# Start-up of the LSTM kernel: loading of Wh, order of the first projection copy, and the TensorE warm-up matmuls

A Trainium2 kernel in raw Bass, reviewed for correctness before it was run.

## The reference

~~~python
import numpy as np
import jax
import jax.numpy as jnp
def _softmax(x, axis=-1):
    return jax.nn.softmax(x, axis=axis)
def _gelu(x):
    return jax.nn.gelu(x, approximate=True)
def _silu(x):
    return jax.nn.silu(x)
def _sigmoid(x):
    return jax.nn.sigmoid(x)
def _layernorm(x, axis=-1, eps=1e-05):
    m = jnp.mean(x, axis=axis, keepdims=True)
    v = jnp.var(x, axis=axis, keepdims=True)
    return (x - m) / jnp.sqrt(v + eps)
def _scatter_add(tgt, idx, src, axis=0):
    return tgt.at[idx].add(src)
def _segment_sum(src, seg, n):
    return jax.ops.segment_sum(src, seg, n)
kernel_name = 'mk_cond_resid_d1_seqx_r4_b29770'
def setup_inputs(seed: int=0):
    np.random.seed(seed)
    _w = jnp.asarray
    def _rec_inputs():
        import jax
        import jax.numpy as jnp
        _rk = jax.random.key(seed)
        x = -0.000125 + 0.9999 * jax.random.normal(jax.random.fold_in(_rk, 1), (8, 256, 256), jnp.float32)
        _lenS = 256 - jax.random.randint(jax.random.fold_in(_rk, 7), (8,), 0, max(1, 256 // 4) + 1, jnp.int32)
        _lenS2 = 256 - jax.random.randint(jax.random.fold_in(_rk, 8), (8,), 0, max(1, 256 // 4) + 1, jnp.int32)
        cond_1024 = -0.00493535 + 1.00056 * jax.random.normal(jax.random.fold_in(_rk, 11), (8, 256), jnp.float32)
        return (x, cond_1024)
    x, cond_1024 = _rec_inputs()
    def _L0_cond_setup():
        import jax, jax.numpy as jnp
        import numpy as np
        def _lstm(x, h0, Wx, Wh, b):
            H = h0.shape[1]
            xW = jnp.einsum('ntd,dk->ntk', x, Wx) + b
            c0 = jnp.zeros_like(h0)
            def step(carry, xw_t):
                prev_h, prev_c = carry
                a = xw_t + prev_h @ Wh
                i = jax.nn.sigmoid(a[:, :H])
                f = jax.nn.sigmoid(a[:, H:2 * H])
                o = jax.nn.sigmoid(a[:, 2 * H:3 * H])
                g = jnp.tanh(a[:, 3 * H:])
                next_c = f * prev_c + i * g
                next_h = o * jnp.tanh(next_c)
                return ((next_h, next_c), next_h)
            _, hs = jax.lax.scan(step, (h0, c0), jnp.swapaxes(xW, 0, 1))
            return jnp.swapaxes(hs, 0, 1)
        key = jax.random.key(seed)
        k_x, k_h0, k_wx, k_wh = jax.random.split(key, 4)
        N, T, D, H = (64, 128, 256, 256)
        x = jax.random.normal(k_x, (N, T, D), dtype=jnp.float32)
        h0 = jax.random.normal(k_h0, (N, H), dtype=jnp.float32)
        Wx = jax.random.normal(k_wx, (D, 4 * H), dtype=jnp.float32) / jnp.sqrt(jnp.float32(D))
        Wh = jax.random.normal(k_wh, (H, 4 * H), dtype=jnp.float32) / jnp.sqrt(jnp.float32(H))
        b = jnp.zeros((4 * H,), dtype=jnp.float32)
        return {'x': x, 'h0': h0, 'Wx': Wx, 'Wh': Wh, 'b': b}
    _L0_cond_all = _L0_cond_setup()
    _L0_cond_in = {k: v for k, v in _L0_cond_all.items() if k in ('Wx', 'Wh', 'b')}
    del _L0_cond_all
    return {'x': x, 'cond_1024': cond_1024, 'L0_cond_Wx': _L0_cond_in['Wx'], 'L0_cond_Wh': _L0_cond_in['Wh'], 'L0_cond_b': _L0_cond_in['b']}
def reference(x, cond_1024, L0_cond_Wx, L0_cond_Wh, L0_cond_b):
    import jax
    import jax.numpy as jnp
    def _L0_cond_ref(x, h0, Wx, Wh, b):
        import jax, jax.numpy as jnp
        import numpy as np
        def _lstm(x, h0, Wx, Wh, b):
            H = h0.shape[1]
            xW = jnp.einsum('ntd,dk->ntk', x, Wx) + b
            c0 = jnp.zeros_like(h0)
            def step(carry, xw_t):
                prev_h, prev_c = carry
                a = xw_t + prev_h @ Wh
                i = jax.nn.sigmoid(a[:, :H])
                f = jax.nn.sigmoid(a[:, H:2 * H])
                o = jax.nn.sigmoid(a[:, 2 * H:3 * H])
                g = jnp.tanh(a[:, 3 * H:])
                next_c = f * prev_c + i * g
                next_h = o * jnp.tanh(next_c)
                return ((next_h, next_c), next_h)
            _, hs = jax.lax.scan(step, (h0, c0), jnp.swapaxes(xW, 0, 1))
            return jnp.swapaxes(hs, 0, 1)
        return _lstm(x, h0, Wx, Wh, b)
    x = x + _L0_cond_ref(x, cond_1024, L0_cond_Wx, L0_cond_Wh, L0_cond_b)
    return x
_drawn_inputs = setup_inputs
def setup_inputs(seed=0):
    import zlib
    import numpy as np
    out = dict(_drawn_inputs(seed))
    spreads = {'L0_cond_b': (0.0, 0.1)}
    factors = {'cond_1024': 4.727}
    for name, (base, spread) in spreads.items():
        noise = np.random.default_rng([zlib.crc32(name.encode()), seed]).standard_normal(out[name].shape)
        drawn = base * np.exp(spread * noise) if base else spread * noise
        out[name] = jnp.asarray(drawn.astype(out[name].dtype))
    for name, factor in factors.items():
        out[name] = (out[name] * factor).astype(out[name].dtype)
    return out
~~~

## The kernel before

This version passed the check below.

~~~python
from contextlib import ExitStack
import concourse.bass as bass
from concourse import mybir
F32 = mybir.dt.float32
ALU = mybir.AluOpType
ACT = mybir.ActivationFunctionType
def lstm_residual_kernel(nc, x, cond, Wx, Wh, b, out):
    N, T, D = x.shape
    HID = cond.shape[1]
    P = 128
    NG = 4
    U = 32
    NQ = P // U
    NC = HID // P
    COLS = NG * NC * U
    IFG = 3 * U
    PARTS = [slice(0, IFG), slice(IFG, 2 * IFG), slice(2 * IFG, COLS)]
    GATE_AT = [0, U, 2 * IFG, 2 * U]
    GATE_STEP = [IFG, IFG, U, IFG]
    BLOCK = 8
    NBLK = T // BLOCK
    ROWS = N * BLOCK
    assert D == HID and NC == 2 and NC * ROWS == P and T % BLOCK == 0
    x_blocks = x.rearrange("n (k t) d -> k n t d", t=BLOCK)
    x_quads = x.rearrange("n (k t) (g j) -> k g n t j", t=BLOCK, g=NQ)
    out_quads = out.rearrange("n (k t) (g j) -> k g n t j", t=BLOCK, g=NQ)
    with ExitStack() as ctx:
        def sb(name, shape, dt=F32):
            return ctx.enter_context(nc.sbuf_tensor(name, shape, dt))
        def pb(name):
            return ctx.enter_context(nc.psum_tensor(name, [P, 512], F32))
        def sem(name):
            return ctx.enter_context(nc.semaphore(name))
        wx_in = sb("wx_in", [P, NC, NG * HID])
        wh_in = sb("wh_in", [P, NC, NG * HID])
        wx = sb("wx", [P, NC, NQ, COLS])
        wh = sb("wh", [P, NC, NQ, COLS])
        b_all = sb("b_all", [P, NG, 4 * U])
        bias = sb("bias", [P, 2, COLS])
        ident = sb("ident", [P, P])
        pick = sb("pick", [P, BLOCK, 2, N])
        x_rows = sb("x_rows", [ROWS, D])
        xT = sb("xT", [P, NC, ROWS])
        xproj = sb("xproj", [P, 2, COLS])
        h_rows = sb("h_rows", [P, BLOCK, NC, U])
        h0_rows = sb("h0_rows", [P, NC, U])
        hT = sb("hT", [P, NC, U])
        xy = sb("xy", [P, BLOCK, NC, U])
        gates = sb("gates", [P, 2, NC, 4 * U])
        tanh_o = sb("tanh_o", [P, NC, U])
        products = sb("products", [P, NC, 2 * U])
        tanh_c = sb("tanh_c", [P, NC, U])
        gates_ps = [[pb(f"gates_ps{k}{part}") for part in range(len(PARTS))] for k in range(2)]
        proj_ps = pb("proj_ps")
        xT_ps = pb("xT_ps")
        def c_ps(s, c):
            return gates_ps[s % 2][c][:, IFG:IFG + U]
        wx_loaded = [sem(f"wx_loaded{c}") for c in range(NC)]
        wh_loaded = sem("wh_loaded")
        b_loaded = sem("b_loaded")
        h0_loaded = sem("h0_loaded")
        x_loaded = sem("x_loaded")
        xy_loaded = sem("xy_loaded")
        y_stored = sem("y_stored")
        zeros_set = sem("zeros_set")
        ps_zeroed = sem("ps_zeroed")
        ident_set = sem("ident_set")
        pick_set = sem("pick_set")
        wx_scaled = sem("wx_scaled")
        wh_scaled = sem("wh_scaled")
        bias_set = sem("bias_set")
        h0_scaled = sem("h0_scaled")
        x_turned = sem("x_turned")
        xT_ready = sem("xT_ready")
        proj_done = sem("proj_done")
        proj_ready = sem("proj_ready")
        injected = sem("injected")
        ifg_done = [sem(f"ifg_done{c}") for c in range(NC)]
        o_done = sem("o_done")
        tanh_done = [sem(f"tanh_done{c}") for c in range(NC)]
        products_done = [sem(f"products_done{c}") for c in range(NC)]
        c_kept = sem("c_kept")
        c_ready = [sem(f"c_ready{c}") for c in range(NC)]
        tanh_c_done = [sem(f"tanh_c_done{c}") for c in range(NC)]
        h_rows_done = [sem(f"h_rows_done{c}") for c in range(NC)]
        hT_ready = [sem(f"hT_ready{c}") for c in range(NC)]
        y_ready = sem("y_ready")
        block = ctx.enter_context(nc.Block())
        @block.sync
        def _(sp):
            def load_x(k):
                sp.dma_start(x_rows[:, :], x_blocks[k]).then_inc(x_loaded, 16)
            def load_xy(k):
                for g in range(NQ):
                    sp.dma_start(xy[U * g:U * g + N, :, :, :].rearrange("p t c u -> p t (c u)"),
                                 x_quads[k, g]).then_inc(xy_loaded, 16)
            def store_y(k):
                sp.wait_ge(y_ready, 2 * k + 2)
                for g in range(NQ):
                    sp.dma_start(out_quads[k, g],
                                 xy[U * g:U * g + N, :, :, :].rearrange("p t c u -> p t (c u)")).then_inc(y_stored, 16)
            load_x(0)
            for g in range(NQ):
                sp.dma_start(wh_in[U * g:U * (g + 1), :, :],
                             Wh[2 * U * g:2 * U * (g + 1), :].rearrange("(c u) k -> u c k", c=NC)).then_inc(wh_loaded, 16)
            for hi in range(2):
                sp.dma_start(b_all[ROWS * hi:ROWS * (hi + 1), :, :],
                             b.rearrange("(q h j) -> h q j", q=NG, h=2)[hi].partition_broadcast(ROWS)).then_inc(b_loaded, 16)
            sp.wait_ge(zeros_set, 3)
            for g in range(NQ):
                sp.dma_start(h0_rows[U * g:U * g + N, :, :].rearrange("p c u -> p (c u)"),
                             cond[:, 2 * U * g:2 * U * (g + 1)]).then_inc(h0_loaded, 16)
            load_xy(0)
            for k in (1, 2):
                sp.wait_ge(x_turned, k)
                load_x(k)
            def swap_xy(k):
                store_y(k)
                sp.wait_ge(y_stored, 16 * NQ * (k + 1))
                load_xy(k + 1)
            with sp.Fori(0, NBLK - 3) as k:
                swap_xy(k)
                sp.wait_ge(x_turned, k + 3)
                load_x(k + 3)
            with sp.Fori(NBLK - 3, NBLK - 1) as k:
                swap_xy(k)
            store_y(NBLK - 1)
            sp.wait_ge(y_stored, 16 * NQ * NBLK)
        @block.gpsimd
        def _(pool):
            nc.gpsimd.memset(ident[:, :], 0.0).then_inc(ident_set, 1)
            pool.wait_ge(ident_set, 1)
            nc.gpsimd.affine_select(out=ident[:, :], in_=ident[:, :], compare_op=ALU.not_equal, fill=1.0,
                                    base=0, pattern=[[-1, P]], channel_multiplier=1).then_inc(ident_set, 1)
            pool.wait_ge(ident_set, 2)
            for hi in range(2):
                nc.gpsimd.tensor_copy(pick[:, :, hi, :],
                                      ident[:, ROWS * hi:ROWS * (hi + 1)].rearrange("p (n t) -> p t n", n=N)
                                      ).then_inc(pick_set, 1)
        def gate_columns(w, q):
            a, d = GATE_AT[q], GATE_STEP[q]
            if d == U:
                return w[..., a:a + 2 * U].rearrange("... (c u) -> ... c u", c=NC)
            return w[..., 0:NC * d].rearrange("... (c d) -> ... c d", c=NC)[..., a:a + U]
        def scaled(w_out, w_in, c, q):
            return (gate_columns(w_out[:, c, :, :], q),
                    w_in[:, c, HID * q:HID * (q + 1)].rearrange("p (g c u) -> p g c u", g=NQ, c=NC))
        WX_BY_ACT = [(1, 0), (1, 1)]
        WH_BY_ACT = [(1, 0), (1, 1), (1, 2)]
        WX_SCALE = [0.5, 0.5, 0.5, 1.0]
        WH_SCALE = [0.25, 0.25, 0.25, 0.5]
        @block.scalar
        def _(act):
            for c in range(NC):
                act.dma_start(wx_in[:, c, :], Wx[P * c:P * (c + 1), :]).then_inc(wx_loaded[c], 16)
            def copy_xT(k):
                act.wait_ge(x_turned, k + 1)
                nc.scalar.copy(xT[:, :, :], xT_ps[:, 0:NC * ROWS].rearrange("p (c r) -> p c r", c=NC)
                               ).then_inc(xT_ready, 1)
            act.wait_ge(wx_loaded[1], 16)
            for c, q in WX_BY_ACT:
                nc.scalar.mul(*scaled(wx, wx_in, c, q), WX_SCALE[q]).then_inc(wx_scaled, 1)
            act.wait_ge(wh_loaded, 16 * NQ)
            for c, q in WH_BY_ACT:
                nc.scalar.mul(*scaled(wh, wh_in, c, q), WH_SCALE[q]).then_inc(wh_scaled, 1)
            def step(k, s):
                t = BLOCK * k + s
                for c in range(NC):
                    act.wait_ge(ifg_done[c], t + 1)
                    nc.scalar.activation(gates[:, s % 2, c, 0:IFG], gates_ps[s % 2][c][:, 0:IFG],
                                         ACT.Tanh).then_inc(tanh_done[c], 1)
                act.wait_ge(o_done, t + 1)
                nc.scalar.activation(tanh_o[:, :, :], gates_ps[s % 2][2][:, 0:NC * U].rearrange("p (c u) -> p c u", c=NC),
                                     ACT.Tanh)
                for c in range(NC):
                    act.wait_ge(c_ready[c], t + 1)
                    nc.scalar.activation(tanh_c[:, c, :], c_ps(s, c), ACT.Tanh, scale=0.5).then_inc(tanh_c_done[c], 1)
            copy_xT(1)
            with act.Fori(0, NBLK - 2) as k:
                for s in range(BLOCK):
                    if s == BLOCK - 1:
                        copy_xT(k + 2)
                    step(k, s)
            with act.Fori(NBLK - 2, NBLK) as k:
                for s in range(BLOCK):
                    step(k, s)
        @block.vector
        def _(dve):
            def copy_proj(k, gg):
                nc.vector.tensor_tensor(xproj[:, gg, :], proj_ps[:, COLS * gg:COLS * (gg + 1)], bias[:, gg, :],
                                        ALU.add).then_inc(proj_ready, 1)
            def add_x(k, part):
                steps_of = slice(BLOCK // 2 * part, BLOCK // 2 * (part + 1))
                xv = xy[:, steps_of, :, :].rearrange("p t c u -> p (t c u)")
                nc.vector.scalar_tensor_tensor(out=xv, in0=h_rows[:, steps_of, :, :].rearrange("p t c u -> p (t c u)"),
                                               scalar=0.5, in1=xv, op0=ALU.mult, op1=ALU.add).then_inc(y_ready, 1)
            def add_up(c, to):
                return nc.vector.scalar_tensor_tensor(out=to, in0=products[:, c, U:2 * U], scalar=0.5,
                                                      in1=products[:, c, 0:U], op0=ALU.mult, op1=ALU.add)
            def step(k, s):
                t = BLOCK * k + s
                def multiply(c):
                    G = gates[:, s % 2, c, :]
                    dve.wait_ge(tanh_done[c], t + 1)
                    nc.vector.scalar_tensor_tensor(out=products[:, c, :], in0=G[:, 0:2 * U], scalar=1.0,
                                                   in1=G[:, 2 * U:4 * U], op0=ALU.add, op1=ALU.mult
                                                   ).then_inc(products_done[c], 1)
                def new_c(c):
                    dve.wait_ge(products_done[c], t + 1)
                    add_up(c, c_ps(s, c)).then_inc(c_ready[c], 1)
                def keep_c(c):
                    add_up(c, gates[:, (s + 1) % 2, c, 3 * U:4 * U]).then_inc(c_kept, 1)
                def hidden(c):
                    dve.wait_ge(tanh_c_done[c], t + 1)
                    nc.vector.scalar_tensor_tensor(out=h_rows[:, s, c, :], in0=tanh_o[:, c, :], scalar=1.0,
                                                   in1=tanh_c[:, c, :], op0=ALU.add, op1=ALU.mult
                                                   ).then_inc(h_rows_done[c], 1)
                def turn(c):
                    dve.wait_ge(h_rows_done[c], t + 1)
                    nc.vector.transpose(hT[:, c, :], h_rows[:, s, c, :]).then_inc(hT_ready[c], 1)
                multiply(0)
                new_c(0)
                multiply(1)
                keep_c(0)
                new_c(1)
                hidden(0)
                keep_c(1)
                turn(0)
                hidden(1)
                turn(1)
            def steps(k, last=False):
                for s in range(BLOCK):
                    step(k, s)
                    if s == BLOCK // 2:
                        dve.wait_ge(xy_loaded, 16 * NQ * (k + 1))
                        add_x(k, 0)
                    if s == BLOCK - 2 and not last:
                        dve.wait_ge(proj_done, k + 2)
                        dve.wait_ge(injected, BLOCK * (k + 1))
                        copy_proj(k + 1, 0)
                        copy_proj(k + 1, 1)
                    if s == BLOCK - 1:
                        dve.wait_ge(h_rows_done[1], BLOCK * (k + 1))
                        add_x(k, 1)
            nc.vector.memset(h0_rows[:, :, :], 0.0).then_inc(zeros_set, 1)
            nc.vector.memset(xy[:, :, :, :], 0.0).then_inc(zeros_set, 1)
            nc.vector.memset(gates[:, 0, :, 3 * U:4 * U], 0.0).then_inc(zeros_set, 1)
            for k in range(2):
                for bank in gates_ps[k]:
                    nc.vector.memset(bank[:, 0:IFG], 0.0).then_inc(ps_zeroed, 1)
            dve.wait_ge(x_turned, 1)
            nc.vector.tensor_copy(xT[:, :, :], xT_ps[:, 0:NC * ROWS].rearrange("p (c r) -> p c r", c=NC)
                                  ).then_inc(xT_ready, 1)
            def scale_rest(w_out, w_in, c, factors, others, done):
                for q in range(NG):
                    if (c, q) not in others:
                        nc.vector.tensor_scalar(*scaled(w_out, w_in, c, q), factors[q], None, ALU.mult).then_inc(done, 1)
            for c in range(NC):
                dve.wait_ge(wx_loaded[c], 16)
                scale_rest(wx, wx_in, c, WX_SCALE, WX_BY_ACT, wx_scaled)
            dve.wait_ge(b_loaded, 32)
            for hi in range(2):
                part = slice(ROWS * hi, ROWS * (hi + 1))
                for q in range(NG):
                    nc.vector.tensor_scalar(gate_columns(bias[part, :, :], q),
                                            b_all[part, q, :].rearrange("p (g c u) -> p g c u", g=2, c=NC),
                                            WX_SCALE[q], None, ALU.mult).then_inc(bias_set, 1)
            dve.wait_ge(h0_loaded, 16 * NQ)
            nc.vector.tensor_scalar(h0_rows[:, :, :], h0_rows[:, :, :], 2.0, None, ALU.mult).then_inc(h0_scaled, 1)
            dve.wait_ge(h0_scaled, 1)
            for c in range(NC):
                nc.vector.transpose(hT[:, c, :], h0_rows[:, c, :]).then_inc(hT_ready[c], 1)
            dve.wait_ge(wh_loaded, 16 * NQ)
            for c in range(NC):
                scale_rest(wh, wh_in, c, WH_SCALE, WH_BY_ACT, wh_scaled)
            dve.wait_ge(bias_set, 2 * NG)
            dve.wait_ge(proj_done, 1)
            copy_proj(0, 0)
            copy_proj(0, 1)
            dve.wait_ge(zeros_set, 3)
            with dve.Fori(0, NBLK - 1) as k:
                steps(k)
            steps(NBLK - 1, last=True)
        @block.tensor
        def _(pe):
            def turn_x():
                for c in range(NC):
                    last = nc.tensor.transpose(xT_ps[:, c * ROWS:(c + 1) * ROWS], x_rows[:, c * P:(c + 1) * P],
                                               ident[0:ROWS, 0:ROWS])
                last.then_inc(x_turned, 1)
            PIECES = [(gg, at, c) for gg in range(2) for at in (0, COLS // 2) for c in range(NC)]
            assert len(PIECES) == BLOCK
            def project(piece):
                gg, at, c = PIECES[piece]
                for hi in range(2):
                    last = nc.tensor.matmul(proj_ps[ROWS * hi:ROWS * (hi + 1), COLS * gg + at:COLS * gg + at + COLS // 2],
                                            xT[:, c, :], wx[:, c, 2 * hi + gg, at:at + COLS // 2],
                                            start=(piece == 0), stop=(c == NC - 1), skip_group_check=True)
                if piece == BLOCK - 1:
                    last.then_inc(proj_done, 1)
            def bank(s, g, part, a, z):
                return gates_ps[s % 2][part][U * g:U * g + N, a:z]
            def inject(s):
                for part, cols in enumerate(PARTS):
                    for g in range(NQ):
                        last = nc.tensor.matmul(bank(s, g, part, 0, cols.stop - cols.start), pick[:, s, g // 2, :], xproj[:, g % 2, cols],
                                                start=True, stop=False, skip_group_check=True)
                last.then_inc(injected, 1)
            def recur(s, c, part, a=0, z=None):
                at = PARTS[part].start
                z = z or PARTS[part].stop - at
                for g in range(NQ):
                    last = nc.tensor.matmul(bank(s, g, part, a, z), hT[:, c, 0:N], wh[:, c, g, at + a:at + z],
                                            start=False, stop=(c == NC - 1), skip_group_check=True)
                return last
            def steps(k, ahead):
                for s in range(BLOCK):
                    t = BLOCK * k + s
                    pe.wait_ge(hT_ready[0], t + 1)
                    recur(s, 0, 0)
                    recur(s, 0, 1, 0, IFG // 2)
                    pe.wait_ge(hT_ready[1], t + 1)
                    recur(s, 1, 0).then_inc(ifg_done[0], 1)
                    recur(s, 0, 1, IFG // 2, IFG)
                    recur(s, 1, 1).then_inc(ifg_done[1], 1)
                    recur(s, 0, 2)
                    recur(s, 1, 2).then_inc(o_done, 1)
                    if s < BLOCK - 1:
                        if s == BLOCK - 2 and ahead == 2:
                            pe.wait_ge(x_loaded, 16 * (k + 3))
                        inject(s + 1)
                        if ahead:
                            project(s + 1)
                        if s == BLOCK - 2 and ahead == 2:
                            turn_x()
                    elif ahead:
                        pe.wait_ge(proj_ready, 2 * (k + 2))
                        if ahead == 2:
                            pe.wait_ge(xT_ready, k + 3)
                        inject(0)
                        if ahead == 2:
                            project(0)
            def warm_up(count):
                for _ in range(count):
                    nc.tensor.matmul(proj_ps[0:U, 0:P], ident[:, 0:U], ident[:, :], start=True, stop=True)
            pe.wait_ge(ident_set, 2)
            warm_up(7)
            pe.wait_ge(x_loaded, 16)
            turn_x()
            warm_up(12)
            pe.wait_ge(xT_ready, 1)
            pe.wait_ge(wx_scaled, NC * NG)
            for piece in range(BLOCK):
                project(piece)
            pe.wait_ge(x_loaded, 32)
            turn_x()
            pe.wait_ge(pick_set, 2)
            pe.wait_ge(ps_zeroed, 2 * len(PARTS))
            pe.wait_ge(proj_ready, 2)
            inject(0)
            pe.wait_ge(xT_ready, 2)
            project(0)
            pe.wait_ge(wh_scaled, NC * NG)
            with pe.Fori(0, NBLK - 2) as k:
                steps(k, 2)
            steps(NBLK - 2, 1)
            steps(NBLK - 1, 0)
_INS = ['x', 'cond_1024', 'L0_cond_Wx', 'L0_cond_Wh', 'L0_cond_b']
_OUTS = [((8, 256, 256), 'float32')]
def kernel(**inputs):
    import numpy as _np
    import concourse.bacc as _bacc
    from concourse import mybir as _mybir
    from concourse.bass_utils import run_bass_kernel_spmd as _run
    nc = _bacc.Bacc("TRN2", target_bir_lowering=False, num_devices=1)
    arrays, args = {}, []
    for name in _INS:
        a = _np.ascontiguousarray(inputs[name])
        arrays[f"in_{name}_dram"] = a
        args.append(nc.dram_tensor(f"in_{name}_dram", a.shape, _mybir.dt.from_np(a.dtype), kind="ExternalInput").ap())
    for i, (shape, dtype) in enumerate(_OUTS):
        dt = _mybir.dt.from_np(_np.dtype(dtype))
        args.append(nc.dram_tensor(f"out_{i}_dram", shape, dt, kind="ExternalOutput").ap())
    lstm_residual_kernel(nc, *args)
    r = _run(nc, [arrays], core_ids=[0])
    got = tuple(r.results[0][f"out_{i}_dram"] for i in range(len(_OUTS)))
    return got[0]
~~~

## The change

The change shortens the prologue before the recurrence begins. The four loads of `Wh` are split between the SP and ACT queues, and the bias load is issued ahead of them. VectorE evacuates the first input projection before it waits for `h0` and `Wh`, so TensorE can inject sooner. Four extra warm-up matmuls keep the array clocked up after the first projection. The warm-up output moves to unused columns of a gate bank, so it cannot overwrite `proj_ps` before it is copied.

~~~diff
--- before.py
+++ after.py
@@ -84,8 +84,11 @@
         tanh_c_done = [sem(f"tanh_c_done{c}") for c in range(NC)]
         h_rows_done = [sem(f"h_rows_done{c}") for c in range(NC)]
         hT_ready = [sem(f"hT_ready{c}") for c in range(NC)]
         y_ready = sem("y_ready")
+        def load_wh(engine, g):
+            engine.dma_start(wh_in[U * g:U * (g + 1), :, :],
+                             Wh[2 * U * g:2 * U * (g + 1), :].rearrange("(c u) k -> u c k", c=NC)).then_inc(wh_loaded, 16)
         block = ctx.enter_context(nc.Block())
         @block.sync
         def _(sp):
             def load_x(k):
@@ -99,14 +102,13 @@
                 for g in range(NQ):
                     sp.dma_start(out_quads[k, g],
                                  xy[U * g:U * g + N, :, :, :].rearrange("p t c u -> p t (c u)")).then_inc(y_stored, 16)
             load_x(0)
-            for g in range(NQ):
-                sp.dma_start(wh_in[U * g:U * (g + 1), :, :],
-                             Wh[2 * U * g:2 * U * (g + 1), :].rearrange("(c u) k -> u c k", c=NC)).then_inc(wh_loaded, 16)
             for hi in range(2):
                 sp.dma_start(b_all[ROWS * hi:ROWS * (hi + 1), :, :],
                              b.rearrange("(q h j) -> h q j", q=NG, h=2)[hi].partition_broadcast(ROWS)).then_inc(b_loaded, 16)
+            for g in range(NQ // 2):
+                load_wh(sp, g)
             sp.wait_ge(zeros_set, 3)
             for g in range(NQ):
                 sp.dma_start(h0_rows[U * g:U * g + N, :, :].rearrange("p c u -> p (c u)"),
                              cond[:, 2 * U * g:2 * U * (g + 1)]).then_inc(h0_loaded, 16)
@@ -152,8 +154,10 @@
         @block.scalar
         def _(act):
             for c in range(NC):
                 act.dma_start(wx_in[:, c, :], Wx[P * c:P * (c + 1), :]).then_inc(wx_loaded[c], 16)
+            for g in range(NQ // 2, NQ):
+                load_wh(act, g)
             def copy_xT(k):
                 act.wait_ge(x_turned, k + 1)
                 nc.scalar.copy(xT[:, :, :], xT_ps[:, 0:NC * ROWS].rearrange("p (c r) -> p c r", c=NC)
                                ).then_inc(xT_ready, 1)
@@ -264,20 +268,20 @@
                 for q in range(NG):
                     nc.vector.tensor_scalar(gate_columns(bias[part, :, :], q),
                                             b_all[part, q, :].rearrange("p (g c u) -> p g c u", g=2, c=NC),
                                             WX_SCALE[q], None, ALU.mult).then_inc(bias_set, 1)
+            dve.wait_ge(bias_set, 2 * NG)
+            dve.wait_ge(proj_done, 1)
+            copy_proj(0, 0)
+            copy_proj(0, 1)
             dve.wait_ge(h0_loaded, 16 * NQ)
             nc.vector.tensor_scalar(h0_rows[:, :, :], h0_rows[:, :, :], 2.0, None, ALU.mult).then_inc(h0_scaled, 1)
             dve.wait_ge(h0_scaled, 1)
             for c in range(NC):
                 nc.vector.transpose(hT[:, c, :], h0_rows[:, c, :]).then_inc(hT_ready[c], 1)
             dve.wait_ge(wh_loaded, 16 * NQ)
             for c in range(NC):
                 scale_rest(wh, wh_in, c, WH_SCALE, WH_BY_ACT, wh_scaled)
-            dve.wait_ge(bias_set, 2 * NG)
-            dve.wait_ge(proj_done, 1)
-            copy_proj(0, 0)
-            copy_proj(0, 1)
             dve.wait_ge(zeros_set, 3)
             with dve.Fori(0, NBLK - 1) as k:
                 steps(k)
             steps(NBLK - 1, last=True)
@@ -341,9 +345,9 @@
                         if ahead == 2:
                             project(0)
             def warm_up(count):
                 for _ in range(count):
-                    nc.tensor.matmul(proj_ps[0:U, 0:P], ident[:, 0:U], ident[:, :], start=True, stop=True)
+                    nc.tensor.matmul(gates_ps[1][2][0:U, P:2 * P], ident[:, 0:U], ident[:, :], start=True, stop=True)
             pe.wait_ge(ident_set, 2)
             warm_up(7)
             pe.wait_ge(x_loaded, 16)
             turn_x()
@@ -351,8 +355,9 @@
             pe.wait_ge(xT_ready, 1)
             pe.wait_ge(wx_scaled, NC * NG)
             for piece in range(BLOCK):
                 project(piece)
+            warm_up(4)
             pe.wait_ge(x_loaded, 32)
             turn_x()
             pe.wait_ge(pick_set, 2)
             pe.wait_ge(ps_zeroed, 2 * len(PARTS))
~~~

## The check

The check is the build for the chip, then a run in the instruction-level simulator with its race detector on. The run must end, and the outputs must be finite and agree with the reference within bounds. The ways it can end:

A. it passes
B. a data race: two accesses to the same memory (SBUF, PSUM or DRAM) that nothing orders, a PSUM bank conflict among them
C. a semaphore race: a wait that different increments can meet, or an increment or clear that is not ordered with a wait and can change what the wait sees
D. deadlock or hang: instructions wait on each other for ever, whether the build finds the cycle, the simulator stops, or the run times out
E. NaN or inf turns up in an output or on the way
F. wrong values: finite, but they differ from the reference by more than the check allows
G. a read of memory that was never written or still holds another tile's data, or an access out of bounds
H. the build refuses the kernel: no space, an operand or instruction that the hardware rules do not allow, or a check of the builder such as low-precision accumulation
I. the chip stops the program with an error

## The review, before the run

**Warm-up target (least trusted).** `warm_up` now writes `gates_ps[1][2][0:U, P:2 * P]`, that is partitions 0–31, columns 128–255.
- Columns: part 2 of `PARTS` is 64 wide, so gates use columns 0–63. The memset covers 0–95. `c_ps` lives only in parts 0 and 1. No byte of 128–255 is read by anyone, so values are safe.
- Bank: every `pb` tensor is `[P, 512]` F32, exactly one 2 KiB bank. VectorE writes this same bank in `nc.vector.memset(bank[:, 0:IFG], 0.0).then_inc(ps_zeroed, 1)`, on all partitions, quadrant 0 included.
- Order: the first `warm_up(7)` waits only on `pe.wait_ge(ident_set, 2)`, which GpSimd raises. `warm_up(12)` adds only `x_loaded`, a DMA. The wait `pe.wait_ge(ps_zeroed, 2 * len(PARTS))` comes much later, just before `inject(0)`. VectorE's memsets wait on nothing from TensorE. Nothing orders the two in either direction.
- Time: GpSimd needs two short instructions over 128 columns, roughly half a microsecond. TensorE then runs seven cold fp32 matmuls. VectorE first sets 64, 512 and 64 columns, then six PSUM banks. `gates_ps[1][2]` is the last, at about 2 µs. The overlap is probable as well as permitted.

The Trainium skill's PSUM page says that two engines on the same bank and 32-partition quadrant collide even at disjoint columns, and that the guard must be by bank and quadrant. In addition, `start=True` clears written bits over the whole bank in that quadrant. The old target `proj_ps` was touched by no other engine until `proj_done`, so the old warm-up needed no such wait.

The rest of the kernel keeps to bank separation. ACT reads bank `c` after `ifg_done[c]`, when TensorE has moved to other banks. VectorE writes `c_ps` after `tanh_done[c]`. `inject(s+1)` uses the other parity, whose last readers precede `hT_ready[1]`. The warm-up is the one exception.

**`warm_up(4)`.** It follows `pe.wait_ge(xT_ready, 1)`, which VectorE raises after all six memsets in its own queue. It is ordered, and it leaves `proj_ps` alone while `copy_proj(0, …)` reads it. Safe.

**`wh_loaded`.** Two DMAs from SP and two from ACT give 64. Both consumers wait for `16 * NQ` = 64, the full total, so no partial set can satisfy the wait. The four partition ranges of `wh_in` are disjoint and written once. Safe.

**Moved `copy_proj(0, …)`.** VectorE now waits for `proj_done` before `h0`. `proj_done` needs `xT_ready` 1 and `wx_scaled` 8. VectorE has already issued its six scalings; ACT supplies two after `wx_loaded[1]`. Neither needs `h0`, `Wh` or `hT`. No cycle.

`bias_set` 8 is waited for first. `proj_ready` reaches 2 as before, and `project(0)` into `proj_ps` still comes after `pe.wait_ge(proj_ready, 2)`. Safe.

**SP order.** `zeros_set` 3 comes from VectorE's first three instructions. `x_turned` 1 and 2 need nothing SP issues afterwards except `load_x(1)`, which it issues between those two waits. Safe.

**Loop counts.** `hT_ready`, `injected`, `proj_ready`, `xT_ready`, `x_turned` and `y_stored` keep the same increments and thresholds; the loops are untouched.

**Builder rules.** The warm-up matmul has K=128, M=32, N=128, one bank, start partition 0. The PSUM count stays at eight banks. No refusal expected.

**Numerics.** Scales, layouts and gate order are unchanged. `inject` starts every quadrant with `start=True`, so warm-up bits do not leak into accumulation. Partitions 8–31 of columns 0–63 still get their zeros from the memset.

The remaining doubt is whether the detector judges PSUM by bank or by bytes; by bytes the kernel would pass.

A 0.17, B 0.76, C 0.02, D 0.01, E 0.005, F 0.01, G 0.01, H 0.01, I 0.005.

Forecast: B.

## The result

The version failed with a data race.

~~~text
PsumBankConflict: PSUM bank conflict (core 0): PE WRITE(gates_ps12) and the earlier DVE WRITE(gates_ps12) both use PSUM bank 5, partitions 0-31, and nothing orders them: the earlier instruction is DVE instruction #9 and engine PE is only synchronized with DVE instructions through #0. Two engines may not access one 2048-byte PSUM bank within the same 32-partition quadrant at the same time, reads included and whether or not their bytes overlap (here partitions 0-127 on DVE and 0-31 on PE): the bank is one single-ported RAM per partition and the hardware does not arbitrate. On trn2 the NEFF runs to completion and NRT reports TRAINIUM_NC_ERROR_TYPE_PSUM_COLLISION (NRT_EXEC_COMPLETED_WITH_ERR, code 1004), a colliding read can return corrupted data and a colliding Activation or DVE write is mostly dropped; measured for every pairing of a PE write, an Activation read or write and a DVE read or write in one block, clean across quadrants and across banks. Order the two with a semaphore wait, or put them on different banks. (neuron-cc's scheduler fences such pairs, in a pass concourse does not run; Tile serializes the accesses to each PSUM bank.)
Prior Instruction I-447 : DVE Memset out=[dt.float32@gates_ps12_set:[[512, 128], [1, 96]]] mode=Const constant=0  update:S[ps_zeroed]++1
Current Instruction I-819 :  PE Matmult wait:S[ident_set]>=2 out=[dt.float32@gates_ps12_set+128:[[512, 32], [1, 128]]] in=[dt.float32@ident_set:[[128, 128], [1, 128]], dt.float32@ident_set:[[128, 128], [1, 32]]] start_tensor_calc=True stop_tensor_calc=True tile_size=(128, 32) tile_position=(0, 0) 
~~~

## The repair

A later version passed the same check. Against the failing version:

~~~diff
--- before.py
+++ after.py
@@ -246,12 +246,12 @@
                     if s == BLOCK - 1:
                         dve.wait_ge(h_rows_done[1], BLOCK * (k + 1))
                         add_x(k, 1)
+            for k in range(2):
+                for bank in gates_ps[k]:
+                    nc.vector.memset(bank[:, 0:IFG], 0.0).then_inc(ps_zeroed, 1)
             nc.vector.memset(h0_rows[:, :, :], 0.0).then_inc(zeros_set, 1)
             nc.vector.memset(xy[:, :, :, :], 0.0).then_inc(zeros_set, 1)
             nc.vector.memset(gates[:, 0, :, 3 * U:4 * U], 0.0).then_inc(zeros_set, 1)
-            for k in range(2):
-                for bank in gates_ps[k]:
-                    nc.vector.memset(bank[:, 0:IFG], 0.0).then_inc(ps_zeroed, 1)
             dve.wait_ge(x_turned, 1)
             nc.vector.tensor_copy(xT[:, :, :], xT_ps[:, 0:NC * ROWS].rearrange("p (c r) -> p c r", c=NC)
                                   ).then_inc(xT_ready, 1)
@@ -348,6 +348,7 @@
                 for _ in range(count):
                     nc.tensor.matmul(gates_ps[1][2][0:U, P:2 * P], ident[:, 0:U], ident[:, :], start=True, stop=True)
             pe.wait_ge(ident_set, 2)
+            pe.wait_ge(ps_zeroed, 2 * len(PARTS))
             warm_up(7)
             pe.wait_ge(x_loaded, 16)
             turn_x()
@@ -360,7 +361,6 @@
             pe.wait_ge(x_loaded, 32)
             turn_x()
             pe.wait_ge(pick_set, 2)
-            pe.wait_ge(ps_zeroed, 2 * len(PARTS))
             pe.wait_ge(proj_ready, 2)
             inject(0)
             pe.wait_ge(xT_ready, 2)
~~~

## Which parts matter

Each of these was run through the same check:

- only the part of the repair at lines 249 to 249 (from `nc.vector.memset(h0_rows[:, :, :], 0.0).then_inc(zeros_set, 1)`) of the failing version: failed with a data race ("RaceCondition: Single-core race (core 0) / WRITE(gates_ps00) without proper synchronization with prior op WRITE(gates_ps00) which is DVE instruction #1, but this WRITE is only synchronized with DVE instructions through #0. / Prior Instruction I-439 : DVE Memset out=[dt.float32@gates_ps00_set:[[512, 128], [1, 96]]] mode=Const constant=0  update:S[ps_zeroed]++1")
- only the part of the repair at lines 252 to 254 (from `for k in range(2):`) of the failing version: deadlocked ("DeadlockException: Deadlock detected! / simulate(): machine quiescent with 20 timeline(s) still parked — deadlock: /   core 0 I-1958: parked on SemWait { wait: SyncWait { sync_type: semaphore, id: 96, ant_name: Some("barrier_Pool_Activation_PE_DVE_SP_gather"), wait_mode: sem_ge_imm, wait_value: Some(4), wait_reg: None }, receive_overhead_ns: 8 }")
- only the part of the repair at lines 351 to 351 (from `warm_up(7)`) of the failing version: passed the check
- only the part of the repair at lines 363 to 363 (from `pe.wait_ge(ps_zeroed, 2 * len(PARTS))`) of the failing version: failed with a data race, as before

## Why

**The fault.** The change moved the warm-up output from `proj_ps` to `gates_ps[1][2][0:U, P:2 * P]`. The columns 128–255 are unused, but the bank is not. Each `pb` tensor is `[P, 512]` F32, which is one 2 KiB bank. VectorE zeroes columns 0–95 of that bank on all 128 partitions with `nc.vector.memset(bank[:, 0:IFG], 0.0).then_inc(ps_zeroed, 1)`. Both engines therefore write partitions 0–31 of one bank.

**How the message comes about.** VectorE issues three SBUF memsets, #1 to #3, and then six bank memsets in the order `gates_ps00` to `gates_ps12`, #4 to #9. The last is the `DVE instruction #9` of the message. Its bank is 3·1 + 2 = 5, as printed.

The refused matmul carries `wait:S[ident_set]>=2`, so it is the first of `warm_up(7)`. GpSimd raises `ident_set`. TensorE has waited on nothing from VectorE so far, hence "only synchronized with DVE instructions through #0". The wait on `ps_zeroed` existed, but it stood far below, just before `inject(0)`. In the old code it stood early enough, because no other engine touched `proj_ps` until `proj_done`.

By the code, `warm_up(12)` was equally unordered, since `x_loaded` comes from a DMA. The tool stopped before it. `warm_up(4)` follows `pe.wait_ge(xT_ready, 1)`, which VectorE raises after the memsets in its queue.

**What repairs it.** The added `pe.wait_ge(ps_zeroed, 2 * len(PARTS))` before `warm_up(7)` is the whole cure, because that part alone passed. Six memsets each add 1, so the value 6 means that all six are done. The memsets wait for nothing, so no cycle arises. VectorE does not touch `gates_ps12` again. This is a real ordering of the two accesses, so it does more than silence the check.

**What does not.**
- Removing the late wait alone failed as before. With the early wait in place, the late one is redundant.
- Moving the six memsets to the front of VectorE's queue orders nothing between the engines. It lets the early wait be met sooner, a gain in time that no run above measures.
- The two halves of that move must go together. The addition alone doubles the memsets and fails with a race on `gates_ps00`. The current instruction is not printed. By the code it is most likely VectorE's own second memset of those bytes, with no wait between the two.
- The deletion alone leaves no increment of `ps_zeroed` anywhere. By the code, TensorE reaches the late wait for 6, just before `inject(0)`, and stays there. The message as printed names one instruction parked on a barrier, not this wait.

Sending only the first two warm-ups back to `proj_ps` should also work (not run).

**Not settled.** The tool reports that nothing orders the two writes. No run shows whether they overlap in time.

## On a chip

Yes, if the two writes meet in time, which no run shows: the Trainium skill's page "PSUM — Partial Sum Buffer" says that the hardware does not arbitrate between two engines on one bank and quadrant even at disjoint columns, that the run ends with status 1004, and that a colliding VectorE write is mostly dropped. By the code, a dropped memset here would mostly spoil partitions 8–31 of columns 0–63, rows that the output DMA and `hT[:, c, 0:N]` do not use, so the error status is the surer harm.

## The review in hindsight

The forecast B was right, and for the reported reason. The deciding step was to treat the new target as a bank and not as a range of columns, and then to ask what TensorE had waited on: "the first `warm_up(7)` waits only on `pe.wait_ge(ident_set, 2)`, which GpSimd raises". The review also named the right partner, the memset of `gates_ps[1][2]`, and the wait on `ps_zeroed` that came too late. Its one open doubt, bank or bytes, is answered by the message, which judges by bank and quadrant.

One flaw is real. The paragraph "Time" gives "roughly half a microsecond" and "about 2 µs" and calls the overlap "probable". Those figures are estimates that no run shows, and the finding did not need them: the tool objects to missing order, not to measured overlap.

## What to carry to other kernels

When scratch output moves to unused columns of a PSUM tensor, check every other engine that touches the same 2 KiB bank in the same 32-partition quadrant, initial memsets included. Disjoint columns do not make it safe. Then, for each such access, find the wait that orders it against the scratch write and see that it stands before the later of the two: here the right wait existed but was placed for a later user of the bank. When initial writes are moved together with their semaphore, move both halves, since a doubled set raced and a missing set hung.
